# A change to a kernel

A Trainium2 kernel in Tile. Each change is traced through the code before it is run; then its result is given, and at the end why.

## The inputs

The reference program's inputs, by name, type and shape:

~~~text
x: float32 [16, 128, 256]
ctx_2048: float32 [16, 128, 256]
L0_attn_Wq: float32 [256, 2048]
L0_attn_bq: float32 [2048]
L0_attn_Wcmp: float32 [256, 1]
L0_attn_bcmp: float32 [1]
L0_attn_Wk: float32 [256, 128]
L0_attn_bk: float32 [128]
L0_attn_Wv: float32 [256, 128]
L0_attn_bv: float32 [128]
L0_attn_Wlk: float32 [256, 2048]
L0_attn_blk: float32 [2048]
L0_attn_Wlv: float32 [256, 2048]
L0_attn_blv: float32 [2048]
L0_attn_qn_w: float32 [128]
L0_attn_kn_w: float32 [128]
L0_attn_Wo: float32 [2048, 256]
L0_attn_bo: float32 [256]
L0_xattn_Wq: float32 [256, 256]
L0_xattn_bq: float32 [256]
L0_xattn_Wkv: float32 [256, 512]
L0_xattn_bkv: float32 [512]
L0_xattn_Wp: float32 [256, 256]
L0_xattn_bp: float32 [256]
L0_ffn_w_gate_up: float32 [2048, 256]
L0_ffn_w_down: float32 [256, 1024]
L1_attn_Wq: float32 [256, 256]
L1_attn_Wk: float32 [256, 256]
L1_attn_Wv: float32 [256, 256]
L1_attn_Wo: float32 [256, 256]
L1_xattn_context_lens: int32 [1]
L1_xattn_Wq: float32 [256, 256]
L1_xattn_bq: float32 [256]
L1_xattn_gq: float32 [256]
L1_xattn_Wk: float32 [256, 256]
L1_xattn_bk: float32 [256]
L1_xattn_gk: float32 [256]
L1_xattn_Wv: float32 [256, 256]
L1_xattn_bv: float32 [256]
L1_xattn_Wk_img: float32 [256, 256]
L1_xattn_bk_img: float32 [256]
L1_xattn_gk_img: float32 [256]
L1_xattn_Wv_img: float32 [256, 256]
L1_xattn_bv_img: float32 [256]
L1_xattn_Wo: float32 [256, 256]
L1_xattn_bo: float32 [256]
L1_ffn_gate_w: float32 [16, 256]
L1_ffn_w1: float32 [16, 352, 256]
L1_ffn_w2: float32 [16, 256, 176]
L1_ffn_shared_w1: float32 [704, 256]
L1_ffn_shared_w2: float32 [256, 352]
~~~

## The kernel

This version passes the check below. Parts that the changes do not touch are left out, as marked.

~~~python
import math
from contextlib import ExitStack
import numpy as np
import concourse.bass as bass
import concourse.tile as tile
from concourse import mybir
from concourse._compat import with_exitstack
from concourse.masks import make_identity
F32 = mybir.dt.float32
BF16 = mybir.dt.bfloat16
U8 = mybir.dt.uint8
U16 = mybir.dt.uint16
AF = mybir.ActivationFunctionType
ALU = mybir.AluOpType
AX = mybir.AxisListType
PSUM = bass.MemoryType.PSUM
P = 128
HID = 256
NB = 16
NT = NB * P
NG = 4
G = 512
NEG = -1e30
ROUND = 12582912.0
def bc(ap, axis, n):
    a = ap.unsqueeze(axis)
    shape = list(a.shape)
    shape[axis] = n
    return a.to_broadcast(shape)
@with_exitstack
def decoder(ctx: ExitStack, tc: tile.TileContext, w: dict, out: bass.AP):
    nc = tc.nc
    const = ctx.enter_context(tc.tile_pool(name="const", bufs=1))
    stat = ctx.enter_context(tc.tile_pool(name="stat", bufs=4))
# ... lines 35 to 37 left out
    xT = [const.tile([P, 2, G], F32, name=f"xT{g}") for g in range(NG)]
    xs = [const.tile([P, HID], F32, name=f"x{t}") for t in range(NB)]
    xT_dram = w["xT"].rearrange("(k p) n -> p k n", p=P)
    for g in range(NG):
        nc.sync.dma_start(out=xT[g], in_=xT_dram[:, :, g * G : (g + 1) * G])
    ctxT_dram = w["ctxT"].rearrange("(k p) n -> p k n", p=P)
    def xTt(t, k):
        return xT[t // 4][:, k, (t % 4) * P : (t % 4 + 1) * P]
    ident = const.tile([P, P], F32, name="ident")
    make_identity(nc, ident)
    ident16 = const.tile([P, P], BF16, name="ident16")
    nc.vector.tensor_copy(ident16, ident)
    causal = const.tile([P, P], F32, name="causal")
    nc.gpsimd.memset(causal, 0.0)
    nc.gpsimd.affine_select(
        out=causal, in_=causal, compare_op=ALU.is_ge, fill=NEG, base=0, pattern=[[-1, P]], channel_multiplier=1
# ... lines 54 to 56 left out
    eps6 = const.tile([P, 1], F32, name="eps6")
    nc.gpsimd.memset(eps6, 1e-6)
    def load_w(pool, name, engine=None):
        ap = w[name]
        k, n = ap.shape[0] // P, ap.shape[1]
        t = pool.tile([P, k, n], F32, name=f"w_{name}")
        (engine or nc.sync).dma_start(out=t, in_=ap.rearrange("(k p) n -> p k n", p=P))
        return t
    def load_row(pool, ap, name, tag=None, bufs=None):
        n = ap.shape[0]
        kw = {} if tag is None else {"tag": tag, "bufs": bufs}
        t = pool.tile([P, n], F32, name=name, **kw)
        nc.gpsimd.dma_start(out=t, in_=ap.partition_broadcast(P))
        return t
    def pad_heads(dst, src, j, i, d):
        nc.gpsimd.memset(dst, 0.0)
        nc.vector.tensor_copy(dst[:, :, :, 0:d], src.rearrange("p (j i d) -> p i j d", j=j, i=i))
    def rsqrt(dst, src, scale, eps):
        nc.scalar.activation(dst, src, AF.Ln, bias=eps, scale=scale)
        nc.scalar.activation(dst, dst, AF.Exp, scale=-0.5)
    def layernorm(g, psum, tag, last=False):
        mv = stat.tile([P, 4, 2], F32, tag="ln_mv", name="ln_mv")
        for i in range(4):
            st = stat.tile([P, 6], F32, tag="ln_st", name="ln_st")
            nc.vector.bn_stats(out=st, in_=xs[4 * g + i])
            nc.vector.bn_aggr(out=mv[:, i, :], in_=st)
        rstd = stat.tile([P, 4], F32, tag="ln_rstd", name="ln_rstd")
        rsqrt(rstd, mv[:, :, 1], 1.0, eps5)
        for i in range(4):
            t = 4 * g + i
            nc.vector.tensor_scalar(
                xs[t], xs[t], mv[:, i, 0:1], rstd[:, i : i + 1], ALU.subtract, ALU.mult
            )
            if last:
                nc.sync.dma_start(out=out[t * P : (t + 1) * P, :], in_=xs[t])
        if last:
            return
        for k in range(2):
            pt = psum.tile([P, 4, P], F32, tag=tag, name="ln_pt")
            for i in range(4):
                nc.tensor.transpose(pt[:, i, :], xs[4 * g + i][:, k * P : (k + 1) * P], ident)
            nc.scalar.copy(xT[g][:, k, :], pt.rearrange("p a b -> p (a b)"))
    def split3(a, parts):
        for n, part in enumerate(parts):
            nc.vector.tensor_copy(part, a)
            if n < 2:
# ... lines 103 to 116 stand in the diff
        bk_c = load_row(pool, w["L0_attn_bk"], "bk_c")
# ... lines 118 to 151 stand in the diff
                (a[:, 1, :], sin, gain[:, 0:32], scale),
                (b[:, 0, :], sin, gain[:, 32:64], -scale),
# ... lines 154 to 166 stand in the diff
            ta, tb = ta[:, :nh], tb[:, :nh]
            nc.vector.tensor_tensor(ta, bc(y[:, :, 0:32], 2, 2), bc(a, 1, nh), ALU.mult)
            nc.gpsimd.tensor_tensor(tb, bc(y[:, :, 32:64], 2, 2), bc(b, 1, nh), ALU.mult)
            nc.vector.tensor_tensor(
                dst[:, :, 0:64],
                ta.rearrange("p h a b -> p h (a b)"),
# ... lines 173 to 347 stand in the diff
        vq = pool.tile([P, NB, HID], BF16, name="vq")
        sv = pool.tile([P, 2], F32, name="sv")
        wq = load_w(pool, "L0_xattn_Wq")
        bq = load_row(pool, w["L0_xattn_bq"], "bq_x")
        wp = load_w(pool, "L0_xattn_Wp")
        bp = load_row(pool, w["L0_xattn_bp"], "bp")
        rows3 = [pool.tile([P, 16, 64], BF16, name=f"rows3_{i}") for i in range(2)]
        for t in rows3:
            nc.gpsimd.memset(t, 0.0)
        def quantised(wk, lhsT, weights, bias, scale, psum, tag):
            pq = psum.tile([P, 16, 16], F32, tag=tag, name="pq")
            for k in range(2):
                nc.tensor.matmul(
                    pq.rearrange("p h d -> p (h d)"), lhsT=lhsT(k), rhs=weights[:, k, :], start=k == 0, stop=k == 1
                )
            a = wk.tile([P, 16, 16], F32, tag="qa", name="qa", bufs=2)
            nc.vector.tensor_tensor(a, pq, bias.rearrange("p (h d) -> p h d", h=16), ALU.add)
            s = stat.tile([P, 16], F32, tag="qs", name="qs")
            nc.vector.tensor_reduce(s, a, AX.X, ALU.max, apply_absolute_value=True)
            nc.vector.tensor_scalar(s, s, scale / 127.0, 1e-8, ALU.mult, ALU.max)
            r = stat.tile([P, 16], F32, tag="qr", name="qr")
            nc.vector.reciprocal(r, s)
            if scale != 1.0:
                nc.vector.tensor_scalar_mul(r, r, scale)
            nc.gpsimd.tensor_tensor(a, a, bc(r, 2, 16), ALU.mult)
            return a, s
        def transposed3(rows, psum, tag):
            pt = psum.tile([P, 8, P], BF16, tag=tag, name="pt3")
            for i in range(8):
                nc.tensor.transpose(pt[:, i, :], rows[:, 2 * i : 2 * i + 2, :].rearrange("p h d -> p (h d)"), ident16)
            return pt
        with tc.tile_pool(name="l0x_1", bufs=1) as p1, tc.tile_pool(name="l0x_p0", bufs=2, space=PSUM) as ps0:
            ctxT = p1.tile([P, 2, NT], F32, name="ctxT")
            for g in range(NG):
                nc.sync.dma_start(out=ctxT[:, :, g * G : (g + 1) * G], in_=ctxT_dram[:, :, g * G : (g + 1) * G])
            wkv = load_w(p1, "L0_xattn_Wkv")
            bkv = load_row(p1, w["L0_xattn_bkv"], "bkv_x")
# ... lines 385 to 388 left out
            for c in range(2):
                for g in range(NG):
                    pv = ps0.tile([P, G], F32, tag="pv", name="pv")
                    for k in range(2):
                        nc.tensor.matmul(
                            pv,
                            lhsT=wkv[:, k, HID + c * P : HID + (c + 1) * P],
                            rhs=ctxT[:, k, g * G : (g + 1) * G],
# ... lines 397 to 399 left out
                    nc.scalar.activation(vT[:, c, g * G : (g + 1) * G], pv, AF.Identity, bias=bv[:, c : c + 1])
            nc.vector.tensor_reduce(sv, vT, AX.X, ALU.max, apply_absolute_value=True)
            nc.vector.tensor_scalar(sv, sv, 1.0 / 127.0, 1e-8, ALU.mult, ALU.max)
            rv = stat.tile([P, 2], F32, tag="rv", name="rv")
            nc.vector.reciprocal(rv, sv)
            for c in range(2):
                nc.vector.tensor_scalar(vT[:, c], vT[:, c], rv[:, c : c + 1], ROUND, ALU.mult, ALU.add)
                nc.vector.tensor_scalar(vqT[:, c], vT[:, c], ROUND, None, ALU.subtract)
            for t4 in range(NG):
                pt = ps0.tile([P, 4, 2, P], BF16, tag="pt3", name="ptv")
                for i in range(4):
                    for c in range(2):
                        at = t4 * G + (i // 2) * 2 * P
                        keys = vqT[:, c, at : at + 2 * P].rearrange("p (w j) -> p j w", j=2)
                        nc.tensor.transpose(pt[:, i, c, :], keys[:, i % 2, :], ident16)
                nc.scalar.copy(vq[:, 4 * t4 : 4 * t4 + 4, :].rearrange("p t (c d) -> p t c d", c=2), pt)
            for t in range(NB + 1):
                if t < NB:
# ... lines 418 to 423 left out
                if t > 0:
                    pt = transposed3(rows3[(t - 1) % 2], ps0, "pt3")
# ... lines 426 to 432 left out
        for h in range(16):
            at = slice(16 * (h % 8), 16 * (h % 8) + 16)
# ... lines 435 to 440 left out
        wk = ph.enter_context(tc.tile_pool(name="l0x_k", bufs=2))
        ps = ph.enter_context(tc.tile_pool(name="l0x_ps", bufs=1, space=PSUM))
        def queries(t):
# ... lines 444 to 448 left out
            qT = qz[t % 4]
            pt = transposed3(rows, ps, "misc")
# ... lines 451 to 460 left out
        def scores(gp, i, u, half, hh, st):
            qT, sq = groups[gp][0][u]
            s = ps.tile([P, 2, G], F32, tag="s", name="s", bufs=3)
            for c in range(2):
                at = (2 * half + c) * G
                nc.tensor.matmul(s[:, c, :], lhsT=qT[:, hh, i, :], rhs=kT[:, i, at : at + G], start=True, stop=True)
            nc.vector.tensor_scalar(
                st["e"][hh][:, half, :],
                s.rearrange("p a b -> p (a b)"),
                sq[:, 2 * i + hh : 2 * i + hh + 1],
                None,
                ALU.mult,
                ALU.max,
                accum_out=st["mx"][:, hh, half : half + 1],
            )
        def exponent(st):
            nm = stat.tile([P, 2], F32, tag="snm", name="snm")
            nc.vector.tensor_reduce(nm, st["mx"], AX.X, ALU.max, negate=True)
            st["nm"] = stat.tile([P, 2], F32, tag="snl", name="snl")
            nc.scalar.activation(st["nm"], nm, AF.Identity, bias=ln255)
        def weights8(gp, i, u, hh, st):
            a = wk.tile([P, 2 * G], U16, tag="a", name="a", bufs=4)
            nc.scalar.activation(
# ... lines 484 to 486 left out
                bias=st["nm"][:, hh : hh + 1],
                accum_out=groups[gp][1][:, u, 2 * i + hh : 2 * i + hh + 1],
            )
            at = wk.tile([P, 8, P], U16, tag="at", name="at", bufs=3)
# ... lines 491 to 528 left out
        steps = [(gp, i, u) for gp in range(NB // 2) for i in range(8) for u in range(2)]
        states, aTs, os = {}, {}, {}
        turns = {(7, 0): (0, 3), (7, 1): (3, 6), (8, 0): (6, 8), (8, 1): (8, 11), (9, 0): (11, 13), (9, 1): (13, 16)}
        with tc.manual_schedule(engines={mybir.EngineType.PE}):
# ... lines 533 to 538 left out
                        "mx": stat.tile([P, 2, 2], F32, tag="smx", name="smx"),
# ... lines 540 to 574 left out
        wk = ph.enter_context(tc.tile_pool(name="l0f_k", bufs=2))
        ps = ph.enter_context(tc.tile_pool(name="l0f_ps", bufs=2, space=PSUM))
# ... lines 577 to 595 left out
                py = ps.tile([P, HID], F32, tag="py", name="py")
# ... lines 597 to 605 left out
        sc = psum.tile([P, 4, P], F32, tag="sc", name="sc", bufs=3)
# ... lines 607 to 612 left out
        nm = stat.tile([P, 4], F32, tag="nm", name="nm")
        nc.vector.tensor_reduce(nm, sc, AX.X, ALU.max, negate=True)
# ... lines 615 to 619 left out
        pt = psum.tile([P, 4, P], F32, tag="tp", name="tp", bufs=2)
# ... lines 621 to 630 left out
        on = wk.tile([P, HID], F32, tag="on", name="on")
# ... lines 632 to 634 left out
        pt = psum.tile([P, 2, P], F32, tag="tp", name="tp_o", bufs=2)
# ... lines 636 to 639 left out
        py = psum.tile([P, HID], F32, tag="tp", name="py", bufs=2)
# ... lines 641 to 656 left out
            rs = stat.tile([P, nh], F32, tag="rs", name="rs")
# ... lines 658 to 670 left out
    with ExitStack() as ph:
        pool = ph.enter_context(tc.tile_pool(name="l1a", bufs=1))
        wk = ph.enter_context(tc.tile_pool(name="l1a_k", bufs=2))
        ps = ph.enter_context(tc.tile_pool(name="l1a_ps", bufs=2, space=PSUM))
# ... lines 675 to 677 left out
        for dst, nm in ((wqP, "L1_attn_WqT"), (wkP, "L1_attn_WkT")):
# ... lines 679 to 682 left out
        wo = load_w(pool, "L1_attn_WoT")
        group = {}
        def inputs_a(t):
# ... lines 686 to 691 left out
                        pp = ps.tile([P, G], F32, tag="proj", name="proj")
# ... lines 693 to 704 left out
            pp = ps.tile([P, HID], F32, tag="proj", name="proj_v")
# ... lines 706 to 714 left out
    with ExitStack() as ph:
        pool = ph.enter_context(tc.tile_pool(name="l1x", bufs=1))
        wk = ph.enter_context(tc.tile_pool(name="l1x_k", bufs=2))
        ps = ph.enter_context(tc.tile_pool(name="l1x_ps", bufs=2, space=PSUM))
        padded = {}
        for nm in ("Wq", "Wk_img"):
            src = load_w(pool, f"L1_xattn_{nm}")
            padded[nm] = pool.tile([P, 2, 4, 4, 32], F32, name=f"P_{nm}")
            for k in range(2):
                pad_heads(padded[nm][:, k], src[:, k], 4, 4, 16)
        for nm in ("bq", "bk_img", "gq", "gk_img"):
            src = load_row(pool, w[f"L1_xattn_{nm}"], f"r_{nm}")
            padded[nm] = pool.tile([P, 4, 4, 32], F32, name=f"P_{nm}")
# ... lines 728 to 730 left out
        wo = load_w(pool, "L1_xattn_Wo")
        bv = load_row(pool, w["L1_xattn_bv_img"], "bv_img")
        bo = load_row(pool, w["L1_xattn_bo"], "bo1")
        for t in range(NB):
            nc.gpsimd.tensor_tensor(xs[t], xs[t], bo, ALU.add)
        def normed(lhsT, weights, bias, gain, tag):
            pp = ps.tile([P, G], F32, tag="proj", name="proj")
            for k in range(2):
                nc.tensor.matmul(
                    pp, lhsT=lhsT(k), rhs=weights[:, k].rearrange("p i j d -> p (i j d)"), start=k == 0, stop=k == 1
                )
            a = wk.tile([P, G], F32, tag="na", name="na")
            nc.vector.tensor_tensor(a, pp, bias.rearrange("p i j d -> p (i j d)"), ALU.add)
            sq = wk.tile([P, G], F32, tag="nsq", name="nsq")
            ss = stat.tile([P, 1], F32, tag="nss", name="nss")
            nc.scalar.activation(sq, a, AF.Square, accum_out=ss)
            rs = stat.tile([P, 1], F32, tag="nrs", name="nrs")
            rsqrt(rs, ss, 1.0 / HID, eps6)
            nc.vector.scalar_tensor_tensor(a, a, rs, gain.rearrange("p i j d -> p (i j d)"), ALU.mult, ALU.mult)
            pt = ps.tile([P, 4, P], F32, tag="proj", name="pt_n")
            for i in range(4):
                nc.tensor.transpose(pt[:, i, :], a[:, i * P : (i + 1) * P], ident)
            aT = wk.tile([P, 4, P], F32, tag=tag, name=tag)
            nc.scalar.copy(aT, pt)
            return aT
        def inputs_x(t):
# ... lines 757 to 760 left out
            qT = normed(lambda k: xTt(t, k), padded["Wq"], padded["bq"], padded["gq"], "qT")
            kT = normed(ctx_t, padded["Wk_img"], padded["bk_img"], padded["gk_img"], "kT")
            pp = ps.tile([P, HID], F32, tag="proj", name="proj_v")
# ... lines 764 to 772 left out
    with ExitStack() as ph:
        pool = ph.enter_context(tc.tile_pool(name="l1f", bufs=1))
        wk = ph.enter_context(tc.tile_pool(name="l1f_k", bufs=2))
        ps = ph.enter_context(tc.tile_pool(name="l1f_ps", bufs=2, space=PSUM))
        NE, IE, IS = 16, 176, 352
# ... lines 778 to 783 left out
        wd = load_w(pool, "L1_ffn_w2T")
        wsd = pool.tile([P, 3, HID], F32, name="wsd")
# ... lines 786 to 789 left out
        for part in range(3):
            o = own[32 * part : 32 * part + 32]
            for base, step, cm in ((0, 1, -IE), (IE - 1, -1, IE)):
                nc.gpsimd.affine_select(
                    out=o, in_=o, compare_op=ALU.is_ge, fill=0.0, base=base, pattern=[[step, NR]], channel_multiplier=cm
# ... lines 795 to 799 left out
        for t in range(NB):
            pl = ps.tile([P, NE], F32, tag="gate", name="pl")
            for k in range(2):
                nc.tensor.matmul(pl, lhsT=xTt(t, k), rhs=wr[:, k, :], start=k == 0, stop=k == 1)
            nm = stat.tile([P, 1], F32, tag="rnm", name="rnm")
            nc.vector.tensor_reduce(nm, pl, AX.X, ALU.max, negate=True)
            pr = wk.tile([P, NE + 2], F32, tag="pr", name="pr")
            nc.vector.memset(pr[:, NE:], -1.0)
            s = stat.tile([P, 1], F32, tag="rsum", name="rsum")
            nc.scalar.activation(pr[:, 0:NE], pl, AF.Exp, bias=nm, accum_out=s)
            nc.vector.reciprocal(s, s)
            nc.vector.tensor_scalar(pr[:, 0:NE], pr[:, 0:NE], s, None, ALU.mult)
            t8 = stat.tile([P, 8], F32, tag="rt8", name="rt8")
            nc.vector.max(out=t8, in_=pr)
            nc.vector.memset(t8[:, 6:8], -1.0)
            rep = wk.tile([P, NE + 2], F32, tag="rrep", name="rrep")
            nc.vector.match_replace(out=rep, in_to_replace=t8, in_values=pr, imm_value=-2.0)
            cmb = wk.tile([P, NE], F32, tag="cmb", name="cmb")
            nc.vector.scalar_tensor_tensor(cmb, rep[:, 0:NE], -1.5, pr[:, 0:NE], ALU.is_lt, ALU.mult)
            split3(cmb, [cmb3[t % 2][:, part, 0:NE] for part in range(3)])
            pt = ps.tile([96, P], BF16, tag="up", name="pt_r")
            nc.tensor.transpose(pt, cmb3[t % 2].rearrange("p a b -> p (a b)"), ident16)
            nc.vector.tensor_copy(share[:, t * P : (t + 1) * P], pt)
        def gated(g, rows, gate, up, spread=None):
            pgu = []
            for wt, tag in ((gate, "gate"), (up, "up")):
                pp = ps.tile([P, G], F32, tag=tag, name=tag)
                for k in range(2):
                    nc.tensor.matmul(pp[:rows], lhsT=wt[:, k, :], rhs=xT[g][:, k, :], start=k == 0, stop=k == 1)
                pgu.append(pp)
            h = wk.tile([P, G], F32, tag="h", name="h", bufs=NI + 3 + 3)
            nc.scalar.activation(h[:rows], pgu[0][:rows], AF.Silu)
            nc.vector.tensor_tensor(h[:rows], h[:rows], pgu[1][:rows], ALU.mult)
            if spread is not None:
                psh = ps.tile([P, G], F32, tag="share", name="psh")
                nc.tensor.matmul(psh, lhsT=spread, rhs=share[:, g * G : (g + 1) * G], start=True, stop=True)
                nc.vector.tensor_tensor(h, h, psh, ALU.mult)
            return h
        for g in range(NG):
            parts = []
            for i in range(3):
                at, rows = i * P, min(P, IS - i * P)
                h = gated(g, rows, wsh[:, :, at : at + rows], wsh[:, :, IS + at : IS + at + rows])
                parts.append((h, wsd[:rows, i, :], rows))
            for i in range(NI):
                at = slice(i * P, (i + 1) * P)
                parts.append((gated(g, P, wg[:, :, at], wu[:, :, at], own[:, at]), wd[:, i, :], P))
            for i4 in range(4):
                t = 4 * g + i4
                py = ps.tile([P, HID], F32, tag="py", name="py")
                for n, (h, wt, rows) in enumerate(parts):
                    nc.tensor.matmul(
                        py, lhsT=h[:rows, i4 * P : (i4 + 1) * P], rhs=wt, start=n == 0, stop=n == len(parts) - 1
                    )
                nc.vector.tensor_tensor(xs[t], xs[t], py, ALU.add)
# ... lines 855 to 861 stand in the diff
]
def _rope_tables():
    inv = np.float32(1.0) / np.float32(10000.0) ** (np.arange(32, dtype=np.float32) * np.float32(2.0 / 64))
    tok = np.arange(P, dtype=np.float32)[:, None] * inv[None, :]
    end = (4 * (np.arange(P) % 32) + 3).astype(np.float32)[:, None] * inv[None, :]
    return np.stack([np.cos(tok), np.sin(tok), np.cos(end), np.sin(end)], axis=1).astype(np.float32)
def kernel(**inputs):
    import concourse.bacc as bacc
    from concourse.bass_utils import run_bass_kernel_spmd
    a = {k: np.asarray(v) for k, v in inputs.items()}
    x = a["x"].reshape(NT, HID)
    arrays = {n: a[n] for n in _NAMES}
    arrays["x"] = x
# ... lines 875 to 880 stand in the diff
    for n in ("Wq", "Wk", "Wv", "Wo"):
        arrays[f"L1_attn_{n}T"] = a[f"L1_attn_{n}"].T
    w1 = a["L1_ffn_w1"]
    half = w1.shape[1] // 2
    arrays["L1_ffn_w1g"] = w1[:, :half].reshape(-1, HID).T
    arrays["L1_ffn_w1u"] = w1[:, half:].reshape(-1, HID).T
    arrays["L1_ffn_w2T"] = a["L1_ffn_w2"].transpose(0, 2, 1).reshape(-1, HID)
    arrays["L1_ffn_gate_wT"] = a["L1_ffn_gate_w"].T
    arrays["L1_ffn_shared_w1T"] = a["L1_ffn_shared_w1"].T
    arrays["L1_ffn_shared_w2T"] = a["L1_ffn_shared_w2"].T
    nc = bacc.Bacc("TRN2", target_bir_lowering=False, num_devices=1)
    feed, aps = {}, {}
    for n, v in arrays.items():
        v = np.ascontiguousarray(v)
        feed[f"in_{n}"] = v
        aps[n] = nc.dram_tensor(f"in_{n}", v.shape, mybir.dt.from_np(v.dtype), kind="ExternalInput").ap()
    out = nc.dram_tensor("out", (NT, HID), F32, kind="ExternalOutput").ap()
    with tile.TileContext(nc) as tc:
        decoder(tc, aps, out)
    r = run_bass_kernel_spmd(nc, [feed], core_ids=[0])
    return r.results[0]["out"].reshape(NB, P, HID)
~~~

## The check

Each version is built for the chip and then run in the instruction-level simulator with its race detector on. The run must end, and the outputs must be finite and agree with the reference within bounds. A version can fail by a data race, a semaphore race, a deadlock, NaN or inf, wrong values, a read of memory that it has not written, or a refusal by the build. The simulator fills memory that was never written with NaN and refuses most reads of bytes that still belong to an earlier tile. Tile gives a tile its slot at its first write; tiles of one tag take their slots in the order in which the code first writes them, while other ready work may be reordered; a deadlock over slots is found when the kernel is built. The race detector takes semaphore waits and drains, with what follows from them, as order. Queue order serves between TensorE's matmuls and transposes, except in the row-tile case below; on another engine it does not order a compute instruction's write after an earlier compute instruction's read, whatever the distance. It also counts as data races, when nothing orders them, two engines on one PSUM bank and 32-partition quadrant, reads included; two matmuls from different row tiles of one tiling mode into one bank and quadrant; and two Pool instructions in which different Q7 cores both read or both write the same 16 partitions, the cores being counted from each operand's start partition. A wait on an engine's compute instruction covers its earlier compute instructions. Most reads of SBUF or PSUM bytes last written under another tensor's name are refused, padding included.

## Change 1, to the kernel above

~~~diff
--- before.py
+++ after.py
@@ -103,14 +103,13 @@
                 nc.vector.tensor_tensor(a, a, part, ALU.subtract)
     NH, D = 16, 128
     NC4 = P // 4
+    NK = NC4 + P
     with ExitStack() as ph:
         pool = ph.enter_context(tc.tile_pool(name="l0a", bufs=1))
-        wp = ph.enter_context(tc.tile_pool(name="l0a_w", bufs=2))
         wk = ph.enter_context(tc.tile_pool(name="l0a_k", bufs=2))
+        ps = ph.enter_context(tc.tile_pool(name="l0a_ps", bufs=2, space=PSUM))
         wcmp = pool.tile([P, 2, 1], F32, name="wcmp")
         nc.sync.dma_start(out=wcmp, in_=w["L0_attn_Wcmp"].rearrange("(k p) n -> p k n", p=P))
-        wk_c = load_w(pool, "L0_attn_Wk")
-        wv_c = load_w(pool, "L0_attn_Wv")
         rope_t = pool.tile([P, 4, 32], F32, name="rope_t")
         nc.sync.dma_start(out=rope_t, in_=w["rope"])
         bcmp = load_row(pool, w["L0_attn_bcmp"], "bcmp")
@@ -118,34 +117,44 @@
         bv_c = load_row(pool, w["L0_attn_bv"], "bv_c")
         qn = load_row(pool, w["L0_attn_qn_w"], "qn")
         kn = load_row(pool, w["L0_attn_kn_w"], "kn")
-        bo = load_row(pool, w["L0_attn_bo"], "bo0")
-        def head_weights(hg):
+        wts, bias = {}, {}
+        for hg in range(4):
             cols = slice(hg * G, (hg + 1) * G)
-            got = {}
-            for nm in ("Wq", "Wlk", "Wlv"):
-                t = wp.tile([P, 2, G], F32, tag=nm, name=f"{nm}_{hg}")
+            for nm in ("Wlk", "Wq", "Wlv"):
+                t = wts[nm, hg] = pool.tile([P, 2, G], F32, name=f"{nm}_{hg}")
                 nc.sync.dma_start(
                     out=t, in_=w[f"L0_attn_{nm}"].rearrange("(k p) n -> p k n", p=P)[:, :, cols]
                 )
-                got[nm] = t
-            for nm in ("bq", "blk", "blv"):
-                got[nm] = load_row(wp, w[f"L0_attn_{nm}"][cols], f"{nm}_{hg}", tag=nm, bufs=2)
-            t = wp.tile([P, 4, HID], F32, tag="Wo", name=f"Wo_{hg}")
+            for nm in ("blk", "bq"):
+                bias[nm, hg] = load_row(pool, w[f"L0_attn_{nm}"][cols], f"{nm}_{hg}")
+            if hg == 0:
+                wk_c = load_w(pool, "L0_attn_Wk")
+                wv_c = load_w(pool, "L0_attn_Wv")
+            t = wts["Wo", hg] = pool.tile([P, 4, HID], F32, name=f"Wo_{hg}")
             nc.sync.dma_start(out=t, in_=w["L0_attn_Wo"][cols, :].rearrange("(h p) n -> p h n", p=P))
-            got["Wo"] = t
-            return got
-        hw = head_weights(0)
+        blv = pool.tile([P, NH], F32, name="blv")
+        nc.gpsimd.dma_start(out=blv, in_=w["L0_attn_blv2"])
+        bo = load_row(pool, w["L0_attn_bo"], "bo0")
         for t in range(NB):
             nc.sync.dma_start(out=xs[t], in_=w["x"][t * P : (t + 1) * P, :])
-        causal_c = pool.tile([P, NC4], F32, name="causal_c")
-        nc.gpsimd.memset(causal_c, 0.0)
-        nc.gpsimd.affine_select(
-            out=causal_c, in_=causal_c, compare_op=ALU.is_ge, fill=NEG, base=-3, pattern=[[-4, NC4]], channel_multiplier=1
-        )
+        mask = pool.tile([P, 2, NK], BF16, name="mask")
+        nc.gpsimd.memset(mask, 0.0)
+        for h in range(2):
+            for cols, base, step in ((slice(0, NC4), -3, -4), (slice(NC4, NK), 0, -1)):
+                nc.gpsimd.affine_select(
+                    out=mask[:, h, cols],
+                    in_=mask[:, h, cols],
+                    compare_op=ALU.is_ge,
+                    fill=NEG,
+                    base=base,
+                    pattern=[[step, cols.stop - cols.start]],
+                    channel_multiplier=1,
+                )
+        gains = pool.tile([P, 64], F32, name="gains")
+        nc.vector.tensor_tensor(gains, qn[:, 64:128], kn[:, 64:128], ALU.mult)
         def rope_tables(gain, at, scale, name):
             a = pool.tile([P, 2, 32], F32, name=f"{name}_a")
             b = pool.tile([P, 2, 32], F32, name=f"{name}_b")
-            r = pool.tile([P, 64], F32, name=f"{name}_r")
             cos, sin = rope_t[:, at, :], rope_t[:, at + 1, :]
             for o, s, wt, k in (
                 (a[:, 0, :], cos, gain[:, 0:32], scale),
@@ -154,13 +163,13 @@
                 (b[:, 1, :], cos, gain[:, 32:64], scale),
             ):
                 nc.vector.scalar_tensor_tensor(o, s, k, wt, ALU.mult, ALU.mult)
-            nc.vector.tensor_scalar_mul(r, gain[:, 64:128], scale)
-            return a, b, r
-        rope_q = rope_tables(qn, 0, 1.0 / math.sqrt(D), "rq")
-        rope_k = rope_tables(kn, 0, 1.0, "rk")
-        rope_c = rope_tables(kn, 2, 1.0, "rc")
+            return a, b
+        nc.vector.tensor_scalar_mul(gains, gains, 1.0 / math.sqrt(D))
+        rope_q = rope_tables(qn, 0, 1.0, "rq")
+        rope_k = rope_tables(kn, 0, 1.0 / math.sqrt(D), "rk")
+        rope_c = rope_tables(kn, 2, 1.0 / math.sqrt(D), "rc")
         def rope(dst, y, tables):
-            a, b, r = tables
+            a, b = tables
             nh = y.shape[1]
             ta = wk.tile([P, 4, 2, 32], F32, tag="rope_a", name="rope_a")
             tb = wk.tile([P, 4, 2, 32], F32, tag="rope_b", name="rope_b")
@@ -173,175 +182,239 @@
                 tb.rearrange("p h a b -> p h (a b)"),
                 ALU.add,
             )
-            nc.gpsimd.tensor_tensor(dst[:, :, 64:128], y[:, :, 64:128], bc(r, 1, nh), ALU.mult)
         entT = pool.tile([P, 2, NB * NC4], F32, name="entT")
         ckT = pool.tile([P, NB * NC4], F32, name="ckT")
-        cv = pool.tile([NC4, NB, D], F32, name="cv")
         wcmp_b = pool.tile([P, 2, P], F32, name="wcmp_b")
         nc.vector.tensor_copy(wcmp_b, wcmp.to_broadcast([P, 2, P]))
-        with tc.tile_pool(name="l0a_p0", bufs=2, space=PSUM) as ps0:
-            for g in range(NG):
-                pl = ps0.tile([P, NC4 * 4, 4], F32, tag="pl", name="pl")
-                for k in range(2):
-                    nc.tensor.matmul(
-                        pl.rearrange("p c r -> p (c r)"), lhsT=wcmp_b[:, k, :], rhs=xT[g][:, k, :], start=k == 0, stop=k == 1
-                    )
-                lg = wk.tile([P, P, 4], F32, tag="big0", name="lg")
-                nc.vector.tensor_scalar(lg, pl, bcmp, None, ALU.add)
-                mx = wk.tile([P, P], F32, tag="mx0", name="mx0")
-                nc.vector.tensor_reduce(mx, lg, AX.X, ALU.max)
-                nc.vector.tensor_tensor(lg, lg, bc(mx, 2, 4), ALU.subtract)
-                nc.scalar.activation(lg, lg, AF.Exp)
-                nc.vector.tensor_reduce(mx, lg, AX.X, ALU.add)
-                nc.vector.reciprocal(mx, mx)
-                nc.vector.tensor_tensor(lg, lg, bc(mx, 2, 4), ALU.mult)
-                for k in range(2):
-                    we = wk.tile([P, P, 4], F32, tag="big1", name="we")
-                    nc.gpsimd.tensor_tensor(we, lg, xT[g][:, k, :].rearrange("p (c r) -> p c r", r=4), ALU.mult)
-                    nc.vector.tensor_reduce(entT[:, k, g * P : (g + 1) * P], we, AX.X, ALU.add)
-                pk = ps0.tile([P, D], F32, tag="pk", name="pk")
-                for k in range(2):
-                    nc.tensor.matmul(
-                        pk, lhsT=entT[:, k, g * P : (g + 1) * P], rhs=wk_c[:, k, :], start=k == 0, stop=k == 1
-                    )
-                ck = wk.tile([P, 1, D], F32, tag="ck", name="ck")
-                nc.vector.tensor_tensor(ck[:, 0, :], pk, bk_c, ALU.add)
-                sq = wk.tile([P, D], F32, tag="cksq", name="cksq")
-                ss = stat.tile([P, 1], F32, tag="ckss", name="ckss")
-                nc.scalar.activation(sq, ck[:, 0, :], AF.Square, accum_out=ss)
-                rs = stat.tile([P, 1], F32, tag="ckrs", name="ckrs")
-                rsqrt(rs, ss, 1.0 / D, eps6)
-                nc.vector.tensor_scalar(ck, ck, rs, None, ALU.mult)
-                ckr = wk.tile([P, 1, D], F32, tag="ckr", name="ckr")
-                rope(ckr, ck, rope_c)
-                pt = ps0.tile([P, P], F32, tag="pt0", name="pt0")
-                nc.tensor.transpose(pt, ckr[:, 0, :], ident)
-                nc.scalar.copy(ckT[:, g * P : (g + 1) * P], pt)
-                pv = ps0.tile([NC4, 4, D], F32, tag="pv0", name="pv0")
-                for i in range(4):
-                    at = (4 * g + i) * NC4
-                    for k in range(2):
-                        nc.tensor.matmul(
-                            pv[:, i, :], lhsT=entT[:, k, at : at + NC4], rhs=wv_c[:, k, :], start=k == 0, stop=k == 1
-                        )
-                nc.vector.tensor_tensor(cv[:, 4 * g : 4 * g + 4, :], pv, bc(bv_c[:NC4], 1, 4), ALU.add)
-        for t in range(NB):
-            nc.gpsimd.tensor_tensor(xs[t], xs[t], bo, ALU.add)
-        ps = ph.enter_context(tc.tile_pool(name="l0a_ps", bufs=2, space=PSUM))
-        def stage1(hg, b, wts):
-            proj = []
-            for nm, bn in (("Wq", "bq"), ("Wlk", "blk"), ("Wlv", "blv")):
-                pp = ps.tile([P, 4, D], F32, tag="proj", name="proj")
-                for k in range(2):
-                    nc.tensor.matmul(
-                        pp.rearrange("p h d -> p (h d)"), lhsT=xTt(b, k), rhs=wts[nm][:, k, :], start=k == 0, stop=k == 1
-                    )
-                t = wk.tile([P, 4, D], F32, tag=f"raw_{nm}", name=f"raw_{nm}", bufs=3 if nm == "Wlv" else 2)
-                nc.vector.tensor_tensor(t, pp, wts[bn].rearrange("p (h d) -> p h d", h=4), ALU.add)
-                proj.append(t)
-            q, lk, lv = proj
-            ss = stat.tile([P, 2, 4], F32, tag="rms_ss", name="rms_ss")
-            for n, t in enumerate((q, lk)):
-                sq = wk.tile([P, 4, D], F32, tag="sq", name="sq")
-                nc.scalar.activation(sq, t, AF.Square)
-                nc.vector.tensor_reduce(ss[:, n, :], sq, AX.X, ALU.add)
-            rs = stat.tile([P, 2, 4], F32, tag="rms_rs", name="rms_rs")
+        cvz = [pool.tile([P, 4, D], F32, name=f"cvz{n}") for n in range(3)]
+        for t in cvz:
+            nc.gpsimd.memset(t, 0.0)
+        def entries(g):
+            pl = ps.tile([P, NC4 * 4, 4], F32, tag="proj", name="pl")
+            for k in range(2):
+                nc.tensor.matmul(
+                    pl.rearrange("p c r -> p (c r)"), lhsT=wcmp_b[:, k, :], rhs=xT[g][:, k, :], start=k == 0, stop=k == 1
+                )
+            lg = wk.tile([P, P, 4], F32, tag="big0", name="lg", bufs=1)
+            nc.vector.tensor_scalar(lg, pl, bcmp, None, ALU.add)
+            mx = wk.tile([P, P], F32, tag="mx0", name="mx0", bufs=1)
+            nc.vector.tensor_reduce(mx, lg, AX.X, ALU.max)
+            nc.vector.tensor_tensor(lg, lg, bc(mx, 2, 4), ALU.subtract)
+            nc.scalar.activation(lg, lg, AF.Exp)
+            nc.vector.tensor_reduce(mx, lg, AX.X, ALU.add)
+            nc.vector.reciprocal(mx, mx)
+            nc.vector.tensor_tensor(lg, lg, bc(mx, 2, 4), ALU.mult)
+            for k in range(2):
+                we = wk.tile([P, P, 4], F32, tag="big1", name="we", bufs=1)
+                nc.gpsimd.tensor_tensor(we, lg, xT[g][:, k, :].rearrange("p (c r) -> p c r", r=4), ALU.mult)
+                nc.vector.tensor_reduce(entT[:, k, g * P : (g + 1) * P], we, AX.X, ALU.add)
+        def entry_keys(g):
+            pk = ps.tile([P, D], F32, tag="proj", name="pk")
+            for k in range(2):
+                nc.tensor.matmul(
+                    pk, lhsT=entT[:, k, g * P : (g + 1) * P], rhs=wk_c[:, k, :], start=k == 0, stop=k == 1
+                )
+            ck = wk.tile([P, 1, D], F32, tag="ck", name="ck", bufs=1)
+            nc.vector.tensor_tensor(ck[:, 0, :], pk, bk_c, ALU.add)
+            sq = wk.tile([P, D], F32, tag="cksq", name="cksq", bufs=1)
+            ss = stat.tile([P, 1], F32, tag="ckss", name="ckss")
+            nc.scalar.activation(sq, ck[:, 0, :], AF.Square, accum_out=ss)
+            rs = stat.tile([P, 1], F32, tag="ckrs", name="ckrs")
             rsqrt(rs, ss, 1.0 / D, eps6)
-            rot = []
-            for n, (t, tab) in enumerate(((q, rope_q), (lk, rope_k))):
-                nc.gpsimd.tensor_tensor(t, t, bc(rs[:, n, :], 2, D), ALU.mult)
-                r = wk.tile([P, 4, D], F32, tag=f"rot{n}", name=f"rot{n}")
-                rope(r, t, tab)
-                rot.append(r)
-            return rot[0], rot[1], lv
-        def stage2(b, q, lk):
-            qkT = []
-            for n, t in enumerate((q, lk)):
+            nc.vector.tensor_scalar(ck, ck, rs, None, ALU.mult)
+            rope(ck, ck, rope_c)
+            nc.vector.tensor_tensor(ck[:, 0, 64:128], ck[:, 0, 64:128], gains, ALU.mult)
+            return ck
+        def entry_keysT(g, ck):
+            pt = ps.tile([P, P], F32, tag="tp", name="pt0")
+            nc.tensor.transpose(pt, ck[:, 0, :], ident)
+            nc.scalar.copy(ckT[:, g * P : (g + 1) * P], pt)
+        def entry_values(b):
+            pv = ps.tile([P, D], F32, tag="tp", name="pv0")
+            for k in range(2):
+                ent = wk.tile([P, 4, NC4], F32, tag="ent", name="ent")
+                nc.gpsimd.tensor_copy(ent, bc(entT[:, k, b * NC4 : (b + 1) * NC4], 1, 4))
+                nc.tensor.matmul(
+                    pv, lhsT=ent.rearrange("p a b -> p (a b)"), rhs=wv_c[:, k, :], start=k == 0, stop=k == 1
+                )
+            for h in range(4):
+                r = slice(NC4 * h, NC4 * h + NC4)
+                nc.vector.tensor_tensor(cvz[b % 3][r, h, :], pv[r], bv_c[r], ALU.add)
+        def project(b, hg, nm):
+            pp = ps.tile([P, 4, D], F32, tag="proj", name="proj")
+            for k in range(2):
+                nc.tensor.matmul(
+                    pp.rearrange("p h d -> p (h d)"), lhsT=xTt(b, k), rhs=wts[nm, hg][:, k, :], start=k == 0, stop=k == 1
+                )
+            return pp
+        def normed(b, hg, st, nm, bn, n):
+            pp = project(b, hg, nm)
+            t = st[nm] = wk.tile([P, 4, D], F32, tag=f"raw_{nm}", name=f"raw_{nm}")
+            nc.vector.tensor_tensor(t, pp, bias[bn, hg].rearrange("p (h d) -> p h d", h=4), ALU.add)
+            sq = wk.tile([P, 4, D], F32, tag="sq", name="sq")
+            nc.scalar.activation(sq, t, AF.Square)
+            nc.vector.tensor_reduce(st["ss"][:, n, :], sq, AX.X, ALU.add)
+            rope(t, t, (rope_k, rope_q)[n])
+            if n == 0:
+                nc.gpsimd.tensor_tensor(t[:, :, 64:128], t[:, :, 64:128], bc(gains, 1, 4), ALU.mult)
+        def norms(st):
+            rs = st["rs"] = stat.tile([P, 2, 4], F32, tag="rms_rs", name="rms_rs")
+            rsqrt(rs, st["ss"], 1.0 / D, eps6)
+            nc.gpsimd.tensor_tensor(st["Wlk"], st["Wlk"], bc(rs[:, 0, :], 2, D), ALU.mult)
+        def values(b, hg, st):
+            pp = project(b, hg, "Wlv")
+            t = st["Wlv"] = wk.tile([P, 4, D], F32, tag="raw_Wlv", name="raw_Wlv", bufs=3)
+            nc.scalar.copy(t, pp)
+        def transposed(b, st):
+            kT = st["kT"] = wk.tile([P, 4, NK], F32, tag="kT", name="kT")
+            nc.gpsimd.tensor_copy(kT[:, :, 0:NC4], bc(ckT[:, b * NC4 : (b + 1) * NC4], 1, 4))
+            qT = st["qT"] = wk.tile([P, 4, P], F32, tag="qT", name="qT")
+            for nm, dst in (("Wlk", kT[:, :, NC4:NK]), ("Wq", qT)):
                 pt = ps.tile([P, 4, P], F32, tag="tp", name="tp_qk")
                 for h in range(4):
-                    nc.tensor.transpose(pt[:, h, :], t[:, h, :], ident)
-                tt = wk.tile([P, 4, P], F32, tag=f"qkT{n}", name=f"qkT{n}")
-                nc.scalar.copy(tt, pt)
-                qkT.append(tt)
-            qT, kT = qkT
-            pc = ps.tile([P, 4, NC4], F32, tag="sc", name="pc")
-            pl = ps.tile([P, 4, P], F32, tag="sc", name="pl")
+                    nc.tensor.transpose(pt[:, h, :], st[nm][:, h, :], ident)
+                nc.scalar.copy(dst, pt)
+        def scores(st):
+            sc = ps.tile([P, 2, G], F32, tag="sc", name="sc", bufs=1)
+            for j in range(2):
+                nc.tensor.matmul(
+                    sc[:, j, 0 : 2 * NK], lhsT=ident16, rhs=mask.rearrange("p a b -> p (a b)"), start=True, stop=False
+                )
+                for h in range(2):
+                    nc.tensor.matmul(
+                        sc[:, j, h * NK : (h + 1) * NK],
+                        lhsT=st["qT"][:, 2 * j + h, :],
+                        rhs=st["kT"][:, 2 * j + h, :],
+                        start=False,
+                        stop=h == 1,
+                    )
+            by_head = sc[:, :, 0 : 2 * NK].rearrange("p j (h k) -> p j h k", h=2)
+            rq = st["rs"][:, 1, :]
+            pair = rq.rearrange("p (j h) -> p j h", j=2)
+            cs = wk.tile([P, 4, NC4], F32, tag="csc", name="csc")
+            nc.vector.tensor_tensor(
+                cs.rearrange("p (j h) k -> p j h k", j=2), by_head[:, :, :, 0:NC4], bc(pair, 3, NC4), ALU.mult
+            )
+            nm = stat.tile([P, 4], F32, tag="lm", name="lm")
+            nc.vector.tensor_reduce(
+                nm.rearrange("p (j h) -> p j h", j=2), by_head[:, :, :, NC4:NK], AX.X, ALU.max, negate=True
+            )
+            nc.vector.tensor_tensor(nm, nm, rq, ALU.mult)
+            sums = stat.tile([P, 2, 4], F32, tag="sums", name="sums")
+            pls = st["pls"] = wk.tile([P, 4, P], F32, tag="pls", name="pls")
             for h in range(4):
-                nc.tensor.matmul(pc[:, h, :], lhsT=qT[:, h, :], rhs=ckT[:, b * NC4 : (b + 1) * NC4], start=True, stop=True)
-            for h in range(4):
-                nc.tensor.matmul(pl[:, h, :], lhsT=qT[:, h, :], rhs=kT[:, h, :], start=True, stop=True)
-            sc = wk.tile([P, 4, NC4], F32, tag="csc", name="csc")
-            nc.vector.tensor_tensor(sc, pc, bc(causal_c, 1, 4), ALU.add)
+                nc.scalar.activation(
+                    pls[:, h, :],
+                    by_head[:, h // 2, h % 2, NC4:NK],
+                    AF.Exp,
+                    bias=nm[:, h : h + 1],
+                    scale=rq[:, h : h + 1],
+                    accum_out=sums[:, 1, h : h + 1],
+                )
             t8 = stat.tile([P, 4, 8], F32, tag="t8", name="t8")
             rep = wk.tile([P, 4, NC4], F32, tag="crep", name="crep")
             for h in range(4):
-                nc.vector.max(out=t8[:, h, :], in_=sc[:, h, :])
+                nc.vector.max(out=t8[:, h, :], in_=cs[:, h, :])
                 nc.vector.match_replace(
-                    out=rep[:, h, :], in_to_replace=t8[:, h, :], in_values=sc[:, h, :], imm_value=-3e38
+                    out=rep[:, h, :], in_to_replace=t8[:, h, :], in_values=cs[:, h, :], imm_value=-3e38
                 )
             m = stat.tile([P, 4], F32, tag="cm", name="cm")
-            nc.vector.tensor_scalar_max(m, t8[:, :, 0], NEG * 1e-5)
-            nc.vector.tensor_tensor(sc, sc, bc(m, 2, NC4), ALU.subtract)
-            nc.scalar.activation(sc, sc, AF.Exp)
-            pcs = wk.tile([P, 4, NC4], F32, tag="pcs", name="pcs")
-            nc.vector.scalar_tensor_tensor(pcs, rep, -2e38, sc, ALU.is_lt, ALU.mult)
-            s = stat.tile([P, 4], F32, tag="csum", name="csum")
-            nc.vector.tensor_reduce(s, pcs, AX.X, ALU.add)
-            nc.vector.tensor_scalar(s, s, 1e-9, 2.0, ALU.max, ALU.mult)
-            nc.vector.reciprocal(s, s)
-            nc.gpsimd.tensor_tensor(pcs, pcs, bc(s, 2, NC4), ALU.mult)
-            sl = wk.tile([P, 4, P], F32, tag="lsc", name="lsc")
-            nc.vector.tensor_tensor(sl, pl, bc(causal, 1, 4), ALU.add)
-            nm = stat.tile([P, 4], F32, tag="lm", name="lm")
-            nc.vector.tensor_reduce(nm, sl, AX.X, ALU.max, negate=True)
-            ls = stat.tile([P, 4], F32, tag="lsum", name="lsum")
-            pls = wk.tile([P, 4, P], F32, tag="pls", name="pls")
-            for h in range(4):
-                nc.scalar.activation(
-                    pls[:, h, :], sl[:, h, :], AF.Exp, bias=nm[:, h : h + 1], accum_out=ls[:, h : h + 1]
-                )
-            nc.vector.tensor_scalar_mul(ls, ls, 2.0)
-            nc.vector.reciprocal(ls, ls)
-            nc.gpsimd.tensor_tensor(pls, pls, bc(ls, 2, P), ALU.mult)
-            return pcs, pls
-        def stage3(b, pcs, pls, lv, wo):
+            nc.vector.tensor_scalar_max(m, t8[:, :, 0], NEG * 1e-15)
+            nc.vector.tensor_tensor(cs, cs, bc(m, 2, NC4), ALU.subtract)
+            nc.scalar.activation(cs, cs, AF.Exp)
+            pcs = st["pcs"] = wk.tile([P, 4, NC4], F32, tag="pcs", name="pcs")
+            nc.vector.scalar_tensor_tensor(pcs, rep, -2e38, cs, ALU.is_lt, ALU.mult)
+            nc.vector.tensor_reduce(sums[:, 0, :], pcs, AX.X, ALU.add)
+            nc.vector.tensor_scalar_max(sums, sums, 1e-9)
+            nc.vector.reciprocal(sums, sums)
+            nc.gpsimd.tensor_tensor(pls, pls, bc(sums[:, 1, :], 2, P), ALU.mult)
+            nc.gpsimd.tensor_tensor(pcs, pcs, bc(sums[:, 0, :], 2, NC4), ALU.mult)
+        def weightsT(st):
             pt = ps.tile([P, 4, P], F32, tag="tp", name="tp_p")
             for h in range(4):
-                nc.tensor.transpose(pt[:, h, :], pls[:, h, :], ident)
-            plT = wk.tile([P, 4, P], F32, tag="plT", name="plT")
-            nc.scalar.copy(plT, pt)
-            pt = ps.tile([NC4, 4, P], F32, tag="tp", name="tp_c")
-            for h in range(4):
-                nc.tensor.transpose(pt[:, h, :], pcs[:, h, :], ident)
-            pcT = wk.tile([NC4, 4, P], F32, tag="pcT", name="pcT")
-            nc.vector.tensor_copy(pcT, pt)
+                nc.tensor.transpose(pt[:, h, :], st["pls"][:, h, :], ident)
+            st["plT"] = wk.tile([P, 4, P], F32, tag="plT", name="plT")
+            nc.scalar.copy(st["plT"], pt)
+            pt = ps.tile([P, P], F32, tag="tp", name="tp_c")
+            nc.tensor.transpose(pt, st["pcs"].rearrange("p h c -> p (h c)"), ident)
+            st["pcT"] = wk.tile([P, P], F32, tag="pcT", name="pcT")
+            nc.vector.tensor_copy(st["pcT"], pt)
+        def contexts(b, st):
             pm = ps.tile([P, 4, P], F32, tag="pm", name="pm", bufs=1)
             for h in range(4):
-                nc.tensor.matmul(pm[:, h, :], lhsT=lv[:, h, :], rhs=plT[:, h, :], start=True, stop=False)
-                nc.tensor.matmul(pm[:, h, :], lhsT=cv[:, b, :], rhs=pcT[:, h, :], start=False, stop=True)
-            mT = wk.tile([P, 4, P], F32, tag="mT", name="mT")
-            nc.scalar.copy(mT, pm)
-            po = ps.tile([P, HID], F32, tag="po", name="po", bufs=1)
+                nc.tensor.matmul(pm[:, h, :], lhsT=st["Wlv"][:, h, :], rhs=st["plT"][:, h, :], start=True, stop=False)
+                nc.tensor.matmul(pm[:, h, :], lhsT=cvz[b % 3][:, h, :], rhs=st["pcT"], start=False, stop=True)
+            st["mT"] = wk.tile([P, 4, P], F32, tag="mT", name="mT")
+            nc.scalar.activation(st["mT"], pm, AF.Copy, scale=0.5)
+        outs = {}
+        def output(b, hg, st):
+            if hg == 0:
+                outs[b] = ps.tile([P, HID], F32, tag="po", name="po", bufs=1)
             for h in range(4):
-                nc.tensor.matmul(po, lhsT=mT[:, h, :], rhs=wo[:, h, :], start=h == 0, stop=h == 3)
-            nc.vector.tensor_tensor(xs[b], xs[b], po, ALU.add)
-        steps = [(hg, b) for hg in range(4) for b in range(NB)]
-        weights = {0: hw}
-        s1, s2 = {}, {}
-        for n in range(len(steps) + 2):
-            if n < len(steps):
-                hg, b = steps[n]
-                if b == 0 and hg < 3:
-                    weights[hg + 1] = head_weights(hg + 1)
-                s1[n] = stage1(hg, b, weights[hg])
-            if 0 <= n - 1 < len(steps):
-                q, lk, lv = s1.pop(n - 1)
-                s2[n - 1] = (*stage2(steps[n - 1][1], q, lk), lv)
-            if 0 <= n - 2 < len(steps):
-                hg, b = steps[n - 2]
-                stage3(b, *s2.pop(n - 2), weights[hg]["Wo"])
-                if hg == 3 and b % 4 == 3:
-                    layernorm(b // 4, ps, "tp")
+                nc.tensor.matmul(
+                    outs[b],
+                    lhsT=st["mT"][:, h, :],
+                    rhs=wts["Wo", hg][:, h, :],
+                    start=hg == 0 and h == 0,
+                    stop=hg == 3 and h == 3,
+                )
+            if hg == 3:
+                nc.vector.tensor_tensor(xs[b], xs[b], outs.pop(b), ALU.add)
+        def output_bias():
+            pb = ps.tile([P, HID], F32, tag="po", name="pb", bufs=1)
+            for h in range(NH):
+                rep = wk.tile([P, P], F32, tag="blv_b", name="blv_b")
+                nc.gpsimd.tensor_copy(rep, blv[:, h : h + 1].to_broadcast([P, P]))
+                nc.tensor.matmul(pb, lhsT=rep, rhs=wts["Wo", h // 4][:, h % 4, :], start=h == 0, stop=h == NH - 1)
+            nc.vector.scalar_tensor_tensor(bo, pb, 0.5, bo, ALU.mult, ALU.add)
+            for t in range(NB):
+                nc.gpsimd.tensor_tensor(xs[t], xs[t], bo, ALU.add)
+        steps = [(b, hg) for b in range(NB) for hg in range(4)]
+        states, cks = {}, {}
+        def at(n):
+            return (*steps[n], states[n]) if 0 <= n < len(steps) else None
+        with tc.manual_schedule(engines={mybir.EngineType.PE}):
+            entries(0)
+            for n in range(len(steps) + 6):
+                if n < len(steps):
+                    states[n] = {"ss": stat.tile([P, 2, 4], F32, tag="rms_ss", name="rms_ss")}
+                new, before, third, fourth = (at(n - i) for i in range(4))
+                if new:
+                    normed(*new, "Wlk", "blk", 0)
+                if fourth:
+                    output(*fourth)
+                if n == 1:
+                    cks[0] = entry_keys(0)
+                if before:
+                    transposed(before[0], before[2])
+                if new:
+                    normed(*new, "Wq", "bq", 1)
+                    norms(new[2])
+                if n == 1:
+                    entry_keysT(0, cks.pop(0))
+                if before:
+                    scores(before[2])
+                if third:
+                    weightsT(third[2])
+                if new:
+                    values(*new)
+                if n % 4 == 1 and n // 4 < NB:
+                    entry_values(n // 4)
+                g, r = (n + 10) // 16, (n + 10) % 16
+                if 1 <= g < NG:
+                    if r == 0:
+                        entries(g)
+                    elif r == 2:
+                        cks[g] = entry_keys(g)
+                    elif r == 4:
+                        entry_keysT(g, cks.pop(g))
+                if third:
+                    contexts(third[0], third[2])
+                if n == 5:
+                    output_bias()
+                if n - 5 >= 0 and (n - 5) % 16 == 15:
+                    layernorm((n - 5) // 16, ps, "tp")
+                states.pop(n - 3, None)
     with ExitStack() as ph:
         pool = ph.enter_context(tc.tile_pool(name="l0x", bufs=1))
         kT = pool.tile([P, 8, NT], BF16, name="kT")
@@ -855,7 +928,7 @@
             layernorm(g, ps, "py", last=True)
 _NAMES = [
     "L0_attn_Wq", "L0_attn_bq", "L0_attn_Wcmp", "L0_attn_bcmp", "L0_attn_Wk", "L0_attn_bk", "L0_attn_Wv",
-    "L0_attn_bv", "L0_attn_Wlk", "L0_attn_blk", "L0_attn_Wlv", "L0_attn_blv", "L0_attn_qn_w", "L0_attn_kn_w",
+    "L0_attn_bv", "L0_attn_Wlk", "L0_attn_blk", "L0_attn_Wlv", "L0_attn_qn_w", "L0_attn_kn_w",
     "L0_attn_Wo", "L0_attn_bo", "L0_xattn_Wq", "L0_xattn_bq", "L0_xattn_Wkv", "L0_xattn_bkv", "L0_xattn_Wp",
     "L0_xattn_bp", "L1_xattn_Wq", "L1_xattn_bq", "L1_xattn_gq", "L1_xattn_Wk_img", "L1_xattn_bk_img",
     "L1_xattn_gk_img", "L1_xattn_Wv_img", "L1_xattn_bv_img", "L1_xattn_Wo", "L1_xattn_bo",
@@ -875,6 +948,7 @@
     arrays["xT"] = x.T
     arrays["rope"] = _rope_tables()
     arrays["ctxT"] = a["ctx_2048"].reshape(NT, HID).T
+    arrays["L0_attn_blv2"] = a["L0_attn_blv"].reshape(-1, P).T
     arrays["L0_xattn_bv2"] = a["L0_xattn_bkv"][HID:].reshape(2, P).T
     arrays["L0_ffn_gu"] = a["L0_ffn_w_gate_up"].T
     arrays["L0_ffn_d"] = a["L0_ffn_w_down"].T
~~~

### Trace

1. The diff, hunk by hunk.
 - `@@103`: adds `NK` = 32 + 128 = 160; drops pool `wp`; opens PSUM pool `ps` (`bufs=2`) at the top of the phase; `wk_c` and `wv_c` load later.
 - `@@118`: all four head groups' weights become resident in `pool`; adds `blv` [P,16], bf16 `mask` [P,2,160] and `gains`.
 - `@@154`: rope tables lose `r`; with `@@173`, `rope` writes only columns 0:64.
 - `@@173`: adds three zeroed `cvz` tiles; splits the stages into functions; PSUM tags are `proj`, `tp`, `sc`, `pm`, `po`; steps become (b, hg); `outs[b]` accumulates over four steps; `output_bias` also uses tag `po`; the loop sits in `tc.manual_schedule(engines={mybir.EngineType.PE})`.
 - `@@855` and `@@875`: `blv` is passed transposed as `L0_attn_blv2`.

2. PSUM space. `proj` has 2 slots of at most 2 KiB, so 2 banks. `tp` takes 2 banks. `sc` is [P,2,512] fp32 = 4 KiB with `bufs=1`, so 2 banks. `pm` takes 1 and `po` takes 1. The sum is 8 banks of 8. It fits exactly, and `po` and `pm` have one slot each.

3. SBUF space. The weights take 16 tiles of 4096 = 65,536 bytes; the biases 8 × 2048 = 16,384. The other `pool` tiles (`entT` 4096, `ckT` 2048, `cvz` 6144, `wcmp_b` 1024, `wk_c`/`wv_c` 2048, rows, tables, mask) bring it to about 101 KiB. The `wk` tags come to about 57 KiB, and the printed `const` tiles to about 34 KiB. With `stat` at a few KiB the total is near 200 KiB against roughly 208 usable. Some `const` lines are left out, so an exact sum cannot be formed; the printed lines show no overflow.

4. Is the mask accumulation legal in `scores`? The mask matmul has `start=True` and writes columns 0:320 of bank j; the two head matmuls use `start=False` on 0:160 and 160:320. The Trainium skill's PSUM page says that a matmul without the first flag adds where the bit is set. One start per bank covers every column, and the two j are in different banks. The largest output is 320 fp32, below 512. The sums are right.

5. Do new vector operands keep the rules? In `entry_values`, `cvz[b % 3][r, h, :]`, `pv[r]` and `bv_c[r]` all start at partition 32h, one quadrant each, and only `pv` is in PSUM. `cs` takes `by_head` from PSUM and `bc(pair, 3, NC4)` from SBUF. Pool operands (`ent`, the kT copy, `rep`) are SBUF only. The unwritten head blocks of `cvz` hold 0.0 from `nc.gpsimd.memset(t, 0.0)`, so no NaN arises in the K=128 product with `pcT`.

6. Is the value bias consistent? `values` no longer adds `blv`. Local weights sum to 1, and `mT` is scaled by 0.5, so each token lacks 0.5·blv·Wo; `output_bias` supplies that as `pb` times 0.5 plus `bo`. `blv` column h holds head h's 128 values, which matches `reshape(-1, P).T`. The algebra closes.

7. First trips of the loop, with `new, before, third, fourth = (at(n - i) for i in range(4))`.
 - n=0: step 0, `normed`, `values`.
 - n=1: `transposed` and `scores` of step 0; `entry_keysT(0,...)` sits between them. But `transposed` reads `ckT[:, 0:32]` for b=0, in the kT copy, before `nc.scalar.copy(ckT[:, g * P : (g + 1) * P], pt)` is issued in code order.

8. That order needs a test: at n=1, `before` is (0, 0), and `transposed(before[0], before[2])` comes above `if n == 1: entry_keysT(0, cks.pop(0))`. The text reads `ckT` columns 0:32 before any line writes `ckT`. Tile derives dependencies from the order of the code, so the copy has no writer to wait for: it reads never-written bytes. This is a second candidate: a read of unwritten memory on step 0 in the simulator. For g=1, `entry_keysT` is at n+10=20, n=10, and the first read is step 16's `transposed` at n=17, so later groups are safe. `entry_values(0)` at n=1 precedes `contexts` of step 0 at n=2, so `cvz` is in order.

9. `po` over the same trips. `fourth` is step n−3.
 - n=3: step 0 is (0, 0); `outs[b] = ps.tile([P, HID], F32, tag="po", name="po", bufs=1)` and its first matmul takes the only slot.
 - n=4: step 1, hg=1, accumulates.
 - n=5: step 2, hg=2, accumulates; later in the same trip `if n == 5: output_bias()` runs and its `pb` is a new tile of tag `po`.
 - n=6: step 3, hg=3, issues the last four matmuls into `outs[0]` and then `nc.vector.tensor_tensor(xs[b], xs[b], outs.pop(b), ALU.add)`, its last reader.

10. Can `pb` get its slot? Its first write needs the release of `outs[0]`, which depends on all accessors, the matmuls and the add of n=6 among them. The loop stands in a manual schedule of PE, so PE takes its matmuls in code order: pb's first matmul precedes n=6's matmuls. pb waits for `outs[0]`, whose last matmuls stand behind pb. No other slot exists, since `bufs=1`. That is a cycle, independent of timing, and it is found while building. Reordering on Pool or VectorE does not help, for both blocked parts are on PE.

11. Remaining places. A middle trip, n=22: `output` of step 19 ends b=4, and the next `outs[5]` begins at n=23 after the add, so plain reuse works. Layernorm at n=20 follows b=3's end at n=18, and its `tp` tiles are short-lived. The last is n=68 for group 3, within range(70). `states.pop(n - 3, None)` comes after `fourth` has used the state. `raw_Wlv` with 3 slots spans steps n, n−1, n−2, which fits.

12. Weighing. Two faults stand: the read of `ckT` ahead of its first write (step 8), and the `po` slot cycle (step 10). The slot cycle is met while the kernel is being scheduled, before the simulator executes any read, so it ranks first; the unwritten read could be reported first only if the builder itself refuses a read of an unwritten tile. The forecast is a deadlock over the single `po` slot at n=5.

Verdict before the run: it deadlocks (chance of passing: 3 in 100).

### Result

The version deadlocked.

~~~text
DeadlockException: Deadlock detected!
Tile blv_b_905 (needed by I-906, InstTensorCopy from kernel.py::367) is waiting for a slot of tag 'blv_b' (without tag= or offset=, a tile's tag is its name) of pool 'l0a_k' (bufs=2); all of that tag's slots are held by blv_b_899, blv_b_902.
Tile kT_1237 (needed by I-1238, InstTensorCopy from kernel.py::270) is waiting for a slot of tag 'kT' (without tag= or offset=, a tile's tag is its name) of pool 'l0a_k' (bufs=2); all of that tag's slots are held by kT_1120, kT_984.
Tile ent_1944 (needed by I-1945, InstTensorCopy from kernel.py::236) is waiting for a slot of tag 'ent' (without tag= or offset=, a tile's tag is its name) of pool 'l0a_k' (bufs=2); all of that tag's slots are held by ent_1460, ent_1463.
Tile pb_898 (needed by I-901, InstMatmult from kernel.py::368) is waiting for a slot of tag 'po' of pool 'l0a_ps' (bufs=1); all of that tag's slots are held by po_550.
If the tiles on a line above must be live at the same time, raise bufs= for their tag or give some of them another tag.
  line 972, in kernel: with tile.TileContext(nc) as tc:
~~~

## Trying a fix

Step 10 found it: `pb_898`, needed by I-901, wants the one `po` slot that `po_550` keeps until n=6; the `blv_b`, `kT` and `ent` lines follow from the blocked PE order. The bias must come after that release. Step 8's early `ckT` read is mended too.

~~~diff
--- before.py
+++ after.py
@@ -386,4 +386,5 @@
                 if n == 1:
                     cks[0] = entry_keys(0)
+                    entry_keysT(0, cks.pop(0))
                 if before:
                     transposed(before[0], before[2])
@@ -391,6 +392,4 @@
                     normed(*new, "Wq", "bq", 1)
                     norms(new[2])
-                if n == 1:
-                    entry_keysT(0, cks.pop(0))
                 if before:
                     scores(before[2])
@@ -411,5 +410,5 @@
                 if third:
                     contexts(third[0], third[2])
-                if n == 5:
+                if n == 6:
                     output_bias()
                 if n - 5 >= 0 and (n - 5) % 16 == 15:
~~~

At n=6 the add of `outs[0]` precedes `output_bias`, and `outs[1]` opens only at n=7, so one `po` slot serves all three in PE order. `ckT` is now written before its first read. No tile or bank is added. The bias still reaches every `xs[t]` before the layernorm at n=20. What remains is the SBUF total near 200 KiB and whatever the simulator finds in code that has not yet run. Chance of passing: 80 in 100.

The patched version passed the check.

The pass confirms that `output_bias` fits at n=6 and that SBUF space and the remaining code satisfy the check; the patched version was not run on a chip. The patch cures the fault; the two hunk groups were run only together. The PE work that stood between `entry_keys(0)` and its transpose now comes after the transpose. The try's sentence that the bias must come after that release is too strict: by the code, the bias call would also fit before n=3, while `po` is free. That place was not run.

## Why change 1 failed

The deciding rule is about one slot: a tile whose first write waits for a release cannot stand, by data or by a fixed PE order, ahead of the instructions that lead to that release. Here the one slot comes from `bufs=1`, and both hold: `tc.manual_schedule` fixes the PE order, and the add at n=6 reads the `xs[0]` that `output_bias` at n=5 writes from `pb` through `bo`. The earlier kernel had no `output_bias` and opened and read `po` within each `stage3`. For `ckT` the rule is that a read placed above the first write has no writer to wait for.

On a chip. The build stops while the instructions are being ordered, so no program exists and nothing reaches a chip.

The trace in hindsight. Steps 9 and 10 decided it, and the message confirms the pair.

Step 3, "the `wk` tags come to about 57 KiB": the printed tags sum to 55,808 bytes, 54.5 KiB. The total is about 189 KiB before `stat`. That step also rests partly on left-out `const` lines. The build's stop names slots, not space.

Step 8's second fault is real in the code. The build stopped first, so its effect was not run. The patched version does not have it: `entry_keysT(0, cks.pop(0))` now follows `entry_keys(0)` directly, above `transposed`.

To carry over. When an accumulator is made to live across several loop trips in a `bufs=1` tag and the engine's order is fixed, list every other tile of that tag and check that none has an instruction on that engine between the accumulator's first matmul and the last instruction of that engine that the accumulator's release depends on. For code moved into the same loop, also check that each buffer's first write stands above its first read.
